# A change to a kernel

A Trainium2 kernel in raw Bass. Each change is traced through the code before it is run; then its result is given, and at the end why.

## The inputs

The reference program's inputs, by name, type and shape:

~~~text
dense_ctx: float32 [2048, 16]
ids: int32 [2048, 40]
tbl_0: float32 [12500, 32]
tbl_1: float32 [12500, 32]
tbl_2: float32 [12500, 32]
tbl_3: float32 [125000, 32]
tbl_4: float32 [1250, 32]
tbl_5: float32 [1250, 32]
tbl_6: float32 [125000, 32]
tbl_7: float32 [12500, 32]
tbl_8: float32 [1250, 32]
tbl_9: float32 [1250, 32]
tbl_10: float32 [125000, 32]
tbl_11: float32 [1250, 32]
tbl_12: float32 [1250, 32]
tbl_13: float32 [1000, 32]
tbl_14: float32 [12500, 32]
tbl_15: float32 [1000, 32]
tbl_16: float32 [1000, 32]
tbl_17: float32 [125000, 32]
tbl_18: float32 [1000, 32]
tbl_19: float32 [12500, 32]
tbl_20: float32 [1000, 32]
tbl_21: float32 [1000, 32]
tbl_22: float32 [12500, 32]
tbl_23: float32 [1000, 32]
tbl_24: float32 [12500, 32]
tbl_25: float32 [1000, 32]
tbl_26: float32 [1250, 32]
tbl_27: float32 [125000, 32]
tbl_28: float32 [12500, 32]
tbl_29: float32 [12500, 32]
tbl_30: float32 [1000, 32]
tbl_31: float32 [12500, 32]
tbl_32: float32 [12500, 32]
tbl_33: float32 [1000, 32]
tbl_34: float32 [12500, 32]
tbl_35: float32 [125000, 32]
tbl_36: float32 [1000, 32]
tbl_37: float32 [1250, 32]
tbl_38: float32 [1250, 32]
tbl_39: float32 [12500, 32]
W_top1: float32 [796, 512]
b_top1: float32 [512]
W_top2: float32 [512, 256]
b_top2: float32 [256]
W_top3: float32 [256, 1]
L0_rec_bilinear_matrices: float32 [780, 32, 32]
~~~

## The kernel

This version passes the check below.

~~~python
from contextlib import ExitStack
import concourse.bass as bass
from concourse import mybir
F32, BF16, I32 = mybir.dt.float32, mybir.dt.bfloat16, mybir.dt.int32
ALU, ACT = mybir.AluOpType, mybir.ActivationFunctionType
P = 128
BATCH, FIELDS, D, DENSE = 2048, 40, 32, 16
HID1, HID2 = 512, 256
BLK = 256
NB = BATCH // BLK
BT = BLK // P
GF = P // D
NG = FIELDS // GF
DMA = 16
def plan():
    units = []
    for G in range(NG):
        for a in range(G):
            units.append((G, a, [[(0, GF, GF * a + k)] for k in range(GF)]))
        i = GF * G
        one = [(0, 1, i + 3), (1, 2, i), (2, 3, i), (3, 4, i + 1)]
        two = [(0, 2, None), (2, 3, i + 1), (3, 4, i + 2)]
        units.append((G, G, [one, two]))
    if len(units) % 2:
        units[0:1] = [(0, 0, [c]) for c in units[0][2]]
    return units
UNITS = plan()
NU = len(UNITS)
FIRST_CHUNK = [sum(len(c) for _, _, c in UNITS[:u]) for u in range(NU + 1)]
CHUNKS = FIRST_CHUNK[NU]
LAST_UNIT_OF = [max(u for u in range(NU) if UNITS[u][0] == G) for G in range(NG)]
FIRST_UNIT_OF = [min(u for u in range(NU) if UNITS[u][0] == G) for G in range(NG)]
LAST_USE_OF = [max(u for u in range(NU) if UNITS[u][1] == g) for g in range(NG)]
SPAN = 8
ZCH = 4 * SPAN
ZT = -(-CHUNKS // ZCH)
H1T, H2T = HID1 // P, HID2 // P
HJ = H1T + H2T + 1
QUARTERS = P // D
PIECES = [8] + [32] * ((CHUNKS - 8) // 32)
PIECE_AT = [sum(PIECES[:p]) for p in range(len(PIECES) + 1)]
NP = len(PIECES)
WIDE = max(PIECES) // QUARTERS * P
assert PIECE_AT[NP] == CHUNKS and not any(n % QUARTERS for n in PIECES)
RING = 5
LAPS = NG // RING
AHEAD = 4
PRE = 3
TURN_AT = {g: FIRST_UNIT_OF[NG - 1] + 1 + 2 * g for g in range(AHEAD)}
TURN_AT |= {4: 3, 5: 7, 6: 12, 7: 18, 8: 25, 9: 33}
LATE = 6
TURN_FIRST = {g: FIRST_UNIT_OF[g] - (1 if g < LATE else 3) for g in range(1, NG)}
MLP_AT = [2, 3, 4, 5, 6, 7, 8]
def place(c):
    tile, r = divmod(c, ZCH)
    q, o = r % 4, r // 4
    return tile, q, o, o == 0, (o == SPAN - 1 or c + 4 >= CHUNKS)
class Turns:
    def __init__(self, first, last):
        self.high, self.low, self.parts, self.rows = {}, {}, {}, {}
        at = [(g, 0, TURN_FIRST[g]) for g in TURN_FIRST] if first else [(g, 0, TURN_AT[g]) for g in range(AHEAD, NG)]
        if not last:
            at += [(g, 1, TURN_AT[g]) for g in range(AHEAD)]
        for g, ahead, u in at:
            late = first and not ahead and g < LATE
            self.high[u if late else u - PRE] = (g, ahead)
            self.low[u if late else u - PRE + 1] = (g, ahead)
            self.parts[u] = (g, ahead)
            self.rows[u if late else u + 1] = (g, ahead)
def tower(nc, ids, dense, tables, m_wide, w1, b1, w2, b2, w3, out):
    ctx = ExitStack()
    with ctx:
        def sb(name, shape, dt):
            return ctx.enter_context(nc.sbuf_tensor(name, shape, dt))
        def sem(name):
            return ctx.enter_context(nc.semaphore(name))
        ident = sb("ident", [P, P], F32)
        identb = sb("identb", [P, P], BF16)
        sel = sb("sel", [P, GF * (SPAN - 1) + 32], F32)
        pass1 = sb("pass1", [P, CHUNKS, P], BF16)
        pass2 = sb("pass2", [P, CHUNKS, P], BF16)
        m_in = sb("m_in", [P, 2, WIDE], F32)
        m_parts = sb("m_parts", [P, 2, 3, WIDE], BF16)
        m_split = nc.dram_tensor("m_split", (NP, P, 3, WIDE), BF16, kind="Internal").ap()
        w1_sb = sb("w1_sb", [P, ZT, HID1], F32)
        w2_sb = sb("w2_sb", [P, H1T, HID2], F32)
        w3_sb = sb("w3_sb", [P, H2T], F32)
        b1_sb = sb("b1_sb", [P, H1T], F32)
        b2_sb = sb("b2_sb", [P, H2T], F32)
        idx_first = sb("idx_first", [P, BT, FIELDS], I32)
        idx = sb("idx", [P, LAPS, BT, FIELDS // LAPS], I32)
        rows = sb("rows", [P, RING, BT, P], F32)
        rest = sb("rest", [P, 2, BT, P], F32)
        parts = sb("parts", [P, 2, BT * GF, 4, D], BF16)
        xparts = sb("xparts", [P, FIELDS, BLK], BF16)
        xcols = sb("xcols", [P, NG, BLK], F32)
        prod = sb("prod", [P, 2, GF, BLK], F32)
        dpad = sb("dpad", [P, BT, 32], F32)
        z = sb("z", [P, ZT, BLK], F32)
        h1 = sb("h1", [P, H1T, BLK], F32)
        h2 = sb("h2", [P, H2T, BLK], F32)
        y = sb("y", [1, BLK], F32)
        Y = [ctx.enter_context(nc.psum_tensor(f"Y{k}", [P, GF, BLK], F32)) for k in range(2)]
        Z = [ctx.enter_context(nc.psum_tensor(f"Z{k}", [P, 512], F32)) for k in range(2)]
        turn = ctx.enter_context(nc.psum_tensor("turn", [P, 512], F32))
        H = ctx.enter_context(nc.psum_tensor("H", [P, 512], F32))
        turnb = turn[:, :].bitcast(BF16)
        s_zero = sem("s_zero")
        s_const = sem("s_const")
        s_idx_first = sem("s_idx_first")
        s_idx = [sem(f"s_idx{k}") for k in range(LAPS)]
        s_begun = sem("s_begun")
        s_rows = [sem(f"s_rows{k}") for k in range(RING)]
        s_hi = sem("s_hi")
        s_rest = sem("s_rest")
        s_mid = sem("s_mid")
        s_parts = sem("s_parts")
        s_turned = sem("s_turned")
        s_cols = sem("s_cols")
        s_y = sem("s_y")
        s_prod = sem("s_prod")
        s_z = sem("s_z")
        s_zs = sem("s_zs")
        s_h = sem("s_h")
        s_hs = sem("s_hs")
        s_min = [sem(f"s_min{k}") for k in range(2)]
        s_mh = sem("s_mh")
        s_mr = sem("s_mr")
        s_mm = sem("s_mm")
        s_ml = sem("s_ml")
        s_ms = [sem(f"s_ms{k}") for k in range(2)]
        s_m = [sem(f"s_m{p}") for p in range(NP)]
        s_w = sem("s_w")
        s_dense = sem("s_dense")
        s_out = sem("s_out")
        block = ctx.enter_context(nc.Block())
        def some(value):
            return not isinstance(value, int) or value > 0
        def rows_by(n, g):
            return (n * LAPS + g // RING + 1) * GF * BT * DMA
        def pieces_at(u):
            return [u + 2] if 0 <= u + 2 < NP else []
        @block.sync
        def _(sp):
            def load_idx(n, lap):
                if not isinstance(n, int):
                    for k in range(RING):
                        sp.wait_ge(s_rows[k], rows_by(n - 1, lap * RING + k))
                w = FIELDS // LAPS
                src = ids.rearrange("(n t p) f -> p n t f", t=BT, p=P)
                if isinstance(n, int):
                    src = src[:, n, :, lap * w:(lap + 1) * w]
                else:
                    src = src[:, bass.ds(n, 1), :, lap * w:(lap + 1) * w].rearrange("p n t f -> p (n t) f")
                sp.dma_start(idx[:, lap, :, :], src).then_inc(s_idx[lap], DMA)
            def load_dense(n):
                if some(n * ZT):
                    sp.wait_ge(s_z, n * ZT)
                src = dense.rearrange("(n t p) f -> p n t f", t=BT, p=P)
                if isinstance(n, int):
                    src = src[:, n, :, :]
                else:
                    src = src[:, bass.ds(n, 1), :, :].rearrange("p n t f -> p (n t) f")
                sp.dma_start(dpad[:, :, 32 - DENSE:32], src).then_inc(s_dense, DMA)
            def store(n):
                sp.wait_ge(s_hs, (n + 1) * HJ)
                dst = out.rearrange("(n b) o -> n (b o)", b=BLK)
                if isinstance(n, int):
                    dst = dst[n:n + 1, :]
                else:
                    dst = dst[bass.ds(n, 1), :]
                sp.dma_start(dst, y[:, :]).then_inc(s_out, DMA)
            sp.dma_start(idx_first[:, :, :], ids[0:BLK, :].rearrange("(t p) f -> p t f", p=P)).then_inc(s_idx_first, DMA)
            for lap in range(LAPS):
                load_idx(1, lap)
            sp.wait_ge(s_const, 1)
            def load_piece(p):
                w = PIECES[p] // QUARTERS * P
                at = PIECE_AT[p] // QUARTERS * P
                sp.dma_start(m_in[:, p % 2, 0:w], m_wide[:, at:at + w]).then_inc(s_min[p % 2], DMA)
            load_piece(0)
            load_piece(1)
            load_dense(0)
            for p in range(NP):
                w = PIECES[p] // QUARTERS * P
                sp.wait_ge(s_ml, p + 1)
                sp.dma_start(m_split[p, :, :, 0:w], m_parts[:, p % 2, :, 0:w]).then_inc(s_ms[p % 2], DMA)
                if p + 2 < NP:
                    load_piece(p + 2)
                sp.wait_ge(s_ms[p % 2], (p // 2 + 1) * DMA)
                for weights, row, part in ((pass1, 0, 0), (pass2, 0, 1), (pass1, 1, 0), (pass2, 1, 1),
                                           (pass1, 2, 0), (pass2, 2, 1), (pass1, 3, 2)):
                    dst = weights[D * row:D * (row + 1), PIECE_AT[p]:PIECE_AT[p + 1], :]
                    sp.dma_start(dst.rearrange("d (q c) n -> d q (c n)", q=QUARTERS),
                                 m_split[p, :, part, 0:w].rearrange("(q d) n -> d q n", d=D)).then_inc(s_m[p], DMA)
                if p == 3:
                    sp.dma_start(w1_sb[:, :, :], w1.rearrange("(t p) n -> p t n", p=P)).then_inc(s_w, DMA)
                    sp.dma_start(w2_sb[:, :, :], w2.rearrange("(t p) n -> p t n", p=P)).then_inc(s_w, DMA)
                    sp.dma_start(w3_sb[:, :], w3).then_inc(s_w, DMA)
                    sp.dma_start(b1_sb[:, :], b1).then_inc(s_w, DMA)
                    sp.dma_start(b2_sb[:, :], b2).then_inc(s_w, DMA)
            load_dense(1)
            with sp.Fori(0, NB - 2) as n:
                load_idx(n + 2, 0)
                store(n)
                load_idx(n + 2, 1)
                load_dense(n + 2)
            store(NB - 2)
            store(NB - 1)
            sp.wait_ge(s_out, NB * DMA)
        @block.gpsimd
        def _(pool):
            pool.memset(ident[:, :], 0.0).then_inc(s_zero, 1)
            pool.memset(identb[:, :], 0.0).then_inc(s_zero, 1)
            pool.memset(sel[:, :], 0.0).then_inc(s_zero, 1)
            pool.memset(dpad[:, :, 0:32 - DENSE], 0.0).then_inc(s_zero, 1)
            pool.wait_ge(s_zero, 4)
            for m in (ident, identb):
                pool.affine_select(out=m[:, :], in_=m[:, :], compare_op=ALU.not_equal, fill=1.0, base=0,
                                   pattern=[[-1, P]], channel_multiplier=1).then_inc(s_zero, 1)
            for s in range(GF):
                c = GF * (SPAN - 1) + s
                pool.wait_ge(s_zero, 6 + s)
                pool.memset(sel[D * s:D * (s + 1), c:c + 1], 1.0).then_inc(s_zero, 1)
            pool.wait_ge(s_zero, 6 + GF)
            pool.engine_nop().then_inc(s_const, 1)
            def gather(n):
                for lap in range(LAPS):
                    if isinstance(n, int):
                        pool.wait_ge(s_idx_first, DMA)
                    else:
                        pool.wait_ge(s_idx[lap], n * DMA)
                    for k in range(RING):
                        g = lap * RING + k
                        if some(2 * (n * NG + g - RING + 1)):
                            pool.wait_ge(s_turned, 2 * (n * NG + g - RING + 1))
                        pool.sem_inc(s_begun, 1)
                        for f in range(GF):
                            for t in range(BT):
                                at = GF * g + f if isinstance(n, int) else GF * k + f
                                which = idx_first[:, t, at:at + 1] if isinstance(n, int) else idx[:, lap, t, at:at + 1]
                                pool.indirect_dma_start(
                                    out=rows[:, k, t, D * f:D * (f + 1)], out_offset=None,
                                    in_=tables[GF * g + f],
                                    in_offset=bass.IndirectOffsetOnAxis(ap=which, axis=0),
                                ).then_inc(s_rows[k], DMA)
            gather(0)
            with pool.Fori(1, NB) as n:
                gather(n)
        @block.tensor
        def _(pe):
            def multiply(n, u, first):
                G, a, chunks = UNITS[u]
                if some(n * NU + u - 1):
                    pe.wait_ge(s_prod, n * NU + u - 1)
                pe.wait_ge(s_cols, 2 * (n * NG + a) + 1)
                for k, chunk in enumerate(chunks):
                    c = FIRST_CHUNK[u] + k
                    if first and c in PIECE_AT:
                        p = PIECE_AT.index(c)
                        pe.wait_ge(s_m[p], 7 * DMA)
                    for s0, s1, i in chunk:
                        x = xparts[:, GF * a if i is None else i, :]
                        last = pe.matmul(Y[u % 2][D * s0:D * s1, k, :], pass1[:, c, D * s0:D * s1], x,
                                         start=True, stop=i is None)
                    for s0, s1, i in chunk:
                        if i is not None:
                            last = pe.matmul(Y[u % 2][D * s0:D * s1, k, :], pass2[0:96, c, D * s0:D * s1],
                                             xparts[0:96, i, :], start=False, stop=True)
                last.then_inc(s_y, 1)
            def add_up(n, u):
                pe.wait_ge(s_prod, n * NU + u + 1)
                for k in range(len(UNITS[u][2])):
                    c = FIRST_CHUNK[u] + k
                    tile, q, o, start, stop = place(c)
                    final = tile == ZT - 1
                    bank = H if final else Z[tile % 2]
                    if c == ZCH * tile:
                        if final:
                            if some(n * HJ):
                                pe.wait_ge(s_hs, n * HJ)
                        elif tile < 2:
                            if some(n * ZT - ZT + tile + 5):
                                pe.wait_ge(s_zs, n * ZT - ZT + tile + 5)
                        else:
                            pe.wait_ge(s_zs, n * ZT + tile - 1)
                    last = pe.matmul(bank[32 * q:32 * q + 32, 0:BLK],
                                     sel[:, GF * (SPAN - 1 - o):GF * (SPAN - 1 - o) + 32],
                                     prod[:, u % 2, k, :], start=start, stop=stop)
                    if c % ZCH == ZCH - 1 or c == CHUNKS - 1:
                        last.then_inc(s_z, 1)
                    if final and q == 3 and start:
                        pe.wait_ge(s_dense, (n + 1) * DMA)
                        for t in range(BT):
                            pe.matmul(H[96:P, t * P:(t + 1) * P], dpad[:, t, :], ident[:, :],
                                      start=False, stop=False, skip_group_check=True)
            def turn_parts(n, g):
                gg = n * NG + g
                if some(2 * gg):
                    pe.wait_ge(s_cols, 2 * gg)
                pe.wait_ge(s_parts, gg + 1)
                for f in range(GF):
                    for t in range(BT):
                        last = pe.transpose(turnb[:, f * BLK + t * P:f * BLK + (t + 1) * P],
                                            parts[:, g % 2, t * GF + f, :, :].rearrange("p a d -> p (a d)"),
                                            identb[:, :])
                last.then_inc(s_turned, 1)
            def turn_rows(n, g):
                pe.wait_ge(s_cols, 2 * (n * NG + g) + 1)
                for t in range(BT):
                    last = pe.transpose(turn[:, t * P:(t + 1) * P], rows[:, g % RING, t, :], ident[:, :])
                last.then_inc(s_turned, 1)
            def mlp(n, j):
                if j == 0:
                    pe.wait_ge(s_zs, (n + 1) * ZT)
                else:
                    pe.wait_ge(s_hs, n * HJ + j)
                if j < H1T:
                    steps = [(w1_sb[:, k, j * P:(j + 1) * P], z[:, k, :]) for k in range(ZT)]
                elif j < H1T + H2T:
                    m = j - H1T
                    steps = [(w2_sb[:, k, m * P:(m + 1) * P], h1[:, k, :]) for k in range(H1T)]
                else:
                    steps = [(w3_sb[:, k:k + 1], h2[:, k, :]) for k in range(H2T)]
                for k, (w, x) in enumerate(steps):
                    last = pe.matmul(H[0:w.shape[1], 0:BLK], w, x, start=k == 0, stop=k == len(steps) - 1)
                last.then_inc(s_h, 1)
            def one_block(n, first, last):
                turns = Turns(first, last)
                for u in range(NU):
                    multiply(n, u, first)
                    if u:
                        add_up(n, u - 1)
                    elif not first:
                        add_up(n - 1, NU - 1)
                    if u in turns.parts:
                        g, ahead = turns.parts[u]
                        turn_parts(n + ahead, g)
                    if u in turns.rows:
                        g, ahead = turns.rows[u]
                        turn_rows(n + ahead, g)
                    if u in MLP_AT and not first:
                        mlp(n - 1, MLP_AT.index(u))
            pe.wait_ge(s_const, 1)
            turn_parts(0, 0)
            turn_rows(0, 0)
            one_block(0, True, False)
            pe.wait_ge(s_w, 5 * DMA)
            with pe.Fori(1, NB - 1) as n:
                one_block(n, False, False)
            one_block(NB - 1, False, True)
            add_up(NB - 1, NU - 1)
            for j in range(HJ):
                mlp(NB - 1, j)
        @block.scalar
        def _(act):
            def high(n, g):
                gg = n * NG + g
                act.wait_ge(s_rows[g % RING], rows_by(n, g))
                if some(2 * gg - 3):
                    act.wait_ge(s_turned, 2 * gg - 3)
                src = rows[:, g % RING, :, :].rearrange("p t (f d) -> p (t f) d", d=D)
                for a in (0, 3):
                    last = act.activation(parts[:, g % 2, :, a, :], src, ACT.Copy)
                last.then_inc(s_hi, 1)
            def middle(n, g):
                act.wait_ge(s_rest, n * NG + g + 1)
                act.activation(parts[:, g % 2, :, 1, :],
                               rest[:, g % 2, :, :].rearrange("p t (f d) -> p (t f) d", d=D),
                               ACT.Copy).then_inc(s_mid, 1)
            def save_parts(n, g):
                act.wait_ge(s_turned, 2 * (n * NG + g) + 1)
                if some(n * NU - NU + LAST_USE_OF[g] + 1):
                    act.wait_ge(s_y, n * NU - NU + LAST_USE_OF[g] + 1)
                act.activation(xparts[:, GF * g:GF * (g + 1), :].rearrange("p f b -> p (f b)"),
                               turnb[:, :], ACT.Copy).then_inc(s_cols, 1)
            def save_rows(n, g):
                act.wait_ge(s_turned, 2 * (n * NG + g) + 2)
                if some(n * NU - NU + LAST_UNIT_OF[g] + 1):
                    act.wait_ge(s_prod, n * NU - NU + LAST_UNIT_OF[g] + 1)
                act.activation(xcols[:, g, :], turn[:, 0:BLK], ACT.Copy).then_inc(s_cols, 1)
            def save_z(n, tile):
                act.wait_ge(s_z, n * ZT + tile + 1)
                if tile < ZT - 1:
                    if some(n * HJ - HJ + H1T):
                        act.wait_ge(s_h, n * HJ - HJ + H1T)
                bank = H if tile == ZT - 1 else Z[tile % 2]
                act.activation(z[:, tile, :], bank[:, 0:BLK], ACT.Copy).then_inc(s_zs, 1)
            def save_h(n, j):
                act.wait_ge(s_h, n * HJ + j + 1)
                if j < H1T:
                    act.activation(h1[:, j, :], H[:, 0:BLK], ACT.Relu, bias=b1_sb[:, j:j + 1]).then_inc(s_hs, 1)
                elif j < H1T + H2T:
                    m = j - H1T
                    act.activation(h2[:, m, :], H[:, 0:BLK], ACT.Relu, bias=b2_sb[:, m:m + 1]).then_inc(s_hs, 1)
                else:
                    if some(n * DMA):
                        act.wait_ge(s_out, n * DMA)
                    act.activation(y[:, :], H[0:1, 0:BLK], ACT.Copy).then_inc(s_hs, 1)
            def tiles_done(u):
                return [t for t in range(ZT) if FIRST_CHUNK[u] < min(ZCH * (t + 1), CHUNKS) <= FIRST_CHUNK[u + 1]]
            def pieces(u):
                for p in pieces_at(u):
                    w = PIECES[p] // QUARTERS * P
                    act.wait_ge(s_min[p % 2], (p // 2 + 1) * DMA)
                    if p >= 2:
                        act.wait_ge(s_ms[p % 2], p // 2 * DMA)
                    act.activation(m_parts[:, p % 2, 0, 0:w], m_in[:, p % 2, 0:w], ACT.Copy).then_inc(s_mh, 1)
                    act.wait_ge(s_mr, p + 1)
                    act.activation(m_parts[:, p % 2, 1, 0:w], m_in[:, p % 2, 0:w], ACT.Copy).then_inc(s_mm, 1)
            def one_block(n, first, last):
                turns = Turns(first, last)
                for u in range(NU):
                    if first:
                        pieces(u)
                    if u in turns.high:
                        g, ahead = turns.high[u]
                        high(n + ahead, g)
                        middle(n + ahead, g)
                    if u:
                        for t in tiles_done(u - 1):
                            save_z(n, t)
                    elif not first:
                        save_z(n - 1, ZT - 1)
                    if u in turns.parts:
                        g, ahead = turns.parts[u]
                        save_parts(n + ahead, g)
                    if u in turns.rows:
                        g, ahead = turns.rows[u]
                        save_rows(n + ahead, g)
                    if u in MLP_AT and not first:
                        save_h(n - 1, MLP_AT.index(u))
            pieces(-2)
            pieces(-1)
            high(0, 0)
            middle(0, 0)
            save_parts(0, 0)
            save_rows(0, 0)
            one_block(0, True, False)
            act.wait_ge(s_w, 5 * DMA)
            with act.Fori(1, NB - 1) as n:
                one_block(n, False, False)
            one_block(NB - 1, False, True)
            save_z(NB - 1, ZT - 1)
            for j in range(HJ):
                save_h(NB - 1, j)
        @block.vector
        def _(dve):
            def left(n, g):
                dve.wait_ge(s_hi, n * NG + g + 1)
                dve.tensor_tensor(rest[:, g % 2, :, :].rearrange("p t (f d) -> p (t f) d", d=D),
                                  rows[:, g % RING, :, :].rearrange("p t (f d) -> p (t f) d", d=D),
                                  parts[:, g % 2, :, 0, :], ALU.subtract).then_inc(s_rest, 1)
            def low(n, g):
                dve.wait_ge(s_mid, n * NG + g + 1)
                dve.tensor_tensor(parts[:, g % 2, :, 2, :],
                                  rest[:, g % 2, :, :].rearrange("p t (f d) -> p (t f) d", d=D),
                                  parts[:, g % 2, :, 1, :], ALU.subtract).then_inc(s_parts, 1)
            def products(n, u):
                G, _, chunks = UNITS[u]
                k = len(chunks)
                dve.wait_ge(s_y, n * NU + u + 1)
                dve.wait_ge(s_cols, 2 * (n * NG + G) + 2)
                dve.tensor_tensor(prod[:, u % 2, 0:k, :], Y[u % 2][:, 0:k, :],
                                  xcols[:, G:G + 1, :].to_broadcast([P, k, BLK]), ALU.mult).then_inc(s_prod, 1)
            def pieces(u):
                for p in pieces_at(u):
                    w = PIECES[p] // QUARTERS * P
                    raw = m_in[:, p % 2, 0:w]
                    dve.wait_ge(s_mh, p + 1)
                    dve.tensor_tensor(raw, raw, m_parts[:, p % 2, 0, 0:w], ALU.subtract).then_inc(s_mr, 1)
                    dve.wait_ge(s_mm, p + 1)
                    dve.tensor_tensor(m_parts[:, p % 2, 2, 0:w], raw, m_parts[:, p % 2, 1, 0:w],
                                      ALU.subtract).then_inc(s_ml, 1)
            def one_block(n, first, last):
                turns = Turns(first, last)
                for u in range(NU):
                    if first:
                        pieces(u)
                    products(n, u)
                    if u in turns.high:
                        g, ahead = turns.high[u]
                        left(n + ahead, g)
                    if u in turns.low:
                        g, ahead = turns.low[u]
                        low(n + ahead, g)
            pieces(-2)
            pieces(-1)
            left(0, 0)
            low(0, 0)
            one_block(0, True, False)
            with dve.Fori(1, NB - 1) as n:
                one_block(n, False, False)
            one_block(NB - 1, False, True)
def kernel(**inputs):
    import numpy as np
    import concourse.bacc as bacc
    from concourse.bass_utils import run_bass_kernel_spmd
    def pair(i, j):
        return i * (2 * FIELDS - i - 1) // 2 + j - i - 1
    bil = np.asarray(inputs["L0_rec_bilinear_matrices"])
    m_rows = np.zeros((D, CHUNKS, GF, D), bil.dtype)
    top1 = np.asarray(inputs["W_top1"])
    w1 = np.zeros((ZT * P, HID1), top1.dtype)
    for u, (G, _, chunks) in enumerate(UNITS):
        for k, chunk in enumerate(chunks):
            c = FIRST_CHUNK[u] + k
            tile, q, o, _, _ = place(c)
            for s0, s1, i in chunk:
                for s in range(s0, s1):
                    j = GF * G + s
                    if i is not None:
                        at = pair(min(i, j), max(i, j))
                        m_rows[:, c, s, :] = bil[at] if i < j else bil[at].T
                        w1[tile * P + 32 * q + GF * o + s] = top1[at]
    m_wide = np.concatenate([
        m_rows[:, a:b].reshape(D, QUARTERS, -1).transpose(1, 0, 2).reshape(P, -1)
        for a, b in zip(PIECE_AT, PIECE_AT[1:])], axis=1)
    pairs = FIELDS * (FIELDS - 1) // 2
    w1[ZT * P - DENSE:] = top1[pairs:]
    nc = bacc.Bacc("TRN2", target_bir_lowering=False, num_devices=1)
    arrays = {}
    def give(name, a):
        a = np.ascontiguousarray(a)
        arrays[name] = a
        return nc.dram_tensor(name, a.shape, mybir.dt.from_np(a.dtype), kind="ExternalInput").ap()
    args = [
        give("ids", inputs["ids"]), give("dense_ctx", inputs["dense_ctx"]),
        [give(f"tbl_{f}", inputs[f"tbl_{f}"]) for f in range(FIELDS)],
        give("m_wide", m_wide), give("w1", w1),
        give("b1", np.asarray(inputs["b_top1"]).reshape(H1T, P).T), give("w2", inputs["W_top2"]),
        give("b2", np.asarray(inputs["b_top2"]).reshape(H2T, P).T),
        give("w3", np.asarray(inputs["W_top3"]).reshape(H2T, P).T),
        nc.dram_tensor("out_0", (BATCH, 1), F32, kind="ExternalOutput").ap(),
    ]
    tower(nc, *args)
    r = run_bass_kernel_spmd(nc, [arrays], core_ids=[0])
    return r.results[0]["out_0"]
~~~

## The check

Each version is built for the chip and then run in the instruction-level simulator with its race detector on. The run must end, and the outputs must be finite and agree with the reference within bounds. A version can fail by a data race, a semaphore race, a deadlock, NaN or inf, wrong values, a read of memory that it has not written, or a refusal by the build. The simulator fills memory that was never written with NaN and refuses most reads of bytes that still belong to an earlier tile.

## Change 1, to the kernel above

~~~diff
--- before.py
+++ after.py
@@ -44,29 +44,23 @@
 assert PIECE_AT[NP] == CHUNKS and not any(n % QUARTERS for n in PIECES)
 RING = 5
 LAPS = NG // RING
-AHEAD = 4
-PRE = 3
-TURN_AT = {g: FIRST_UNIT_OF[NG - 1] + 1 + 2 * g for g in range(AHEAD)}
-TURN_AT |= {4: 3, 5: 7, 6: 12, 7: 18, 8: 25, 9: 33}
-LATE = 6
-TURN_FIRST = {g: FIRST_UNIT_OF[g] - (1 if g < LATE else 3) for g in range(1, NG)}
-MLP_AT = [2, 3, 4, 5, 6, 7, 8]
+LAG = 2
+PRODS = 4
+AHEAD = 5
+TURN_AT = {0: 43, 1: 46, 2: 48, 3: 50, 4: 52, 5: 1, 6: 6, 7: 11, 8: 18, 9: 26}
+TURN_FIRST = {g: FIRST_UNIT_OF[g] - (1 if g < 6 else 4) for g in range(1, NG)}
+MLP_AT = [3, 4, 5, 6, 7, 8, 9]
+STORE_AT = 10
+assert NU % PRODS == 0
 def place(c):
     tile, r = divmod(c, ZCH)
     q, o = r % 4, r // 4
     return tile, q, o, o == 0, (o == SPAN - 1 or c + 4 >= CHUNKS)
-class Turns:
-    def __init__(self, first, last):
-        self.high, self.low, self.parts, self.rows = {}, {}, {}, {}
-        at = [(g, 0, TURN_FIRST[g]) for g in TURN_FIRST] if first else [(g, 0, TURN_AT[g]) for g in range(AHEAD, NG)]
-        if not last:
-            at += [(g, 1, TURN_AT[g]) for g in range(AHEAD)]
-        for g, ahead, u in at:
-            late = first and not ahead and g < LATE
-            self.high[u if late else u - PRE] = (g, ahead)
-            self.low[u if late else u - PRE + 1] = (g, ahead)
-            self.parts[u] = (g, ahead)
-            self.rows[u if late else u + 1] = (g, ahead)
+def turns_in(first, last):
+    at = {u: (g, 0) for g, u in TURN_FIRST.items()} if first else {TURN_AT[g]: (g, 0) for g in range(AHEAD, NG)}
+    if not last:
+        at |= {TURN_AT[g]: (g, 1) for g in range(AHEAD)}
+    return at
 def tower(nc, ids, dense, tables, m_wide, w1, b1, w2, b2, w3, out):
     ctx = ExitStack()
     with ctx:
@@ -75,12 +69,12 @@
         def sem(name):
             return ctx.enter_context(nc.semaphore(name))
         ident = sb("ident", [P, P], F32)
-        identb = sb("identb", [P, P], BF16)
         sel = sb("sel", [P, GF * (SPAN - 1) + 32], F32)
         pass1 = sb("pass1", [P, CHUNKS, P], BF16)
         pass2 = sb("pass2", [P, CHUNKS, P], BF16)
         m_in = sb("m_in", [P, 2, WIDE], F32)
-        m_parts = sb("m_parts", [P, 2, 3, WIDE], BF16)
+        shared = sb("shared", [P, 3 * WIDE], F32)
+        m_parts = shared[:, :].bitcast(BF16).rearrange("p (k a n) -> p k a n", k=2, a=3)
         m_split = nc.dram_tensor("m_split", (NP, P, 3, WIDE), BF16, kind="Internal").ap()
         w1_sb = sb("w1_sb", [P, ZT, HID1], F32)
         w2_sb = sb("w2_sb", [P, H1T, HID2], F32)
@@ -90,33 +84,35 @@
         idx_first = sb("idx_first", [P, BT, FIELDS], I32)
         idx = sb("idx", [P, LAPS, BT, FIELDS // LAPS], I32)
         rows = sb("rows", [P, RING, BT, P], F32)
-        rest = sb("rest", [P, 2, BT, P], F32)
-        parts = sb("parts", [P, 2, BT * GF, 4, D], BF16)
+        rest = sb("rest", [P, 2, BLK], F32)
+        parts = sb("parts", [P, 2, 3, BLK], BF16)
+        x_split = nc.dram_tensor("x_split", (NG, P, 3, BLK), BF16, kind="Internal").ap()
         xparts = sb("xparts", [P, FIELDS, BLK], BF16)
         xcols = sb("xcols", [P, NG, BLK], F32)
-        prod = sb("prod", [P, 2, GF, BLK], F32)
+        prod = sb("prod", [P, PRODS, GF, BLK], F32)
         dpad = sb("dpad", [P, BT, 32], F32)
         z = sb("z", [P, ZT, BLK], F32)
-        h1 = sb("h1", [P, H1T, BLK], F32)
-        h2 = sb("h2", [P, H2T, BLK], F32)
+        h1 = shared[:, 0:H1T * BLK].rearrange("p (k b) -> p k b", k=H1T)
+        h2 = shared[:, H1T * BLK:(H1T + H2T) * BLK].rearrange("p (k b) -> p k b", k=H2T)
         y = sb("y", [1, BLK], F32)
         Y = [ctx.enter_context(nc.psum_tensor(f"Y{k}", [P, GF, BLK], F32)) for k in range(2)]
         Z = [ctx.enter_context(nc.psum_tensor(f"Z{k}", [P, 512], F32)) for k in range(2)]
         turn = ctx.enter_context(nc.psum_tensor("turn", [P, 512], F32))
         H = ctx.enter_context(nc.psum_tensor("H", [P, 512], F32))
-        turnb = turn[:, :].bitcast(BF16)
         s_zero = sem("s_zero")
         s_const = sem("s_const")
         s_idx_first = sem("s_idx_first")
         s_idx = [sem(f"s_idx{k}") for k in range(LAPS)]
         s_begun = sem("s_begun")
         s_rows = [sem(f"s_rows{k}") for k in range(RING)]
+        s_turned = sem("s_turned")
+        s_cols = sem("s_cols")
         s_hi = sem("s_hi")
         s_rest = sem("s_rest")
         s_mid = sem("s_mid")
         s_parts = sem("s_parts")
-        s_turned = sem("s_turned")
-        s_cols = sem("s_cols")
+        s_xs = [sem(f"s_xs{k}") for k in range(2)]
+        s_x = [sem(f"s_x{k}") for k in range(2)]
         s_y = sem("s_y")
         s_prod = sem("s_prod")
         s_z = sem("s_z")
@@ -143,7 +139,7 @@
         @block.sync
         def _(sp):
             def load_idx(n, lap):
-                if not isinstance(n, int):
+                if some(n * 1 - 1):
                     for k in range(RING):
                         sp.wait_ge(s_rows[k], rows_by(n - 1, lap * RING + k))
                 w = FIELDS // LAPS
@@ -162,6 +158,19 @@
                 else:
                     src = src[:, bass.ds(n, 1), :, :].rearrange("p n t f -> p (n t) f")
                 sp.dma_start(dpad[:, :, 32 - DENSE:32], src).then_inc(s_dense, DMA)
+            def spread(n, g):
+                gg = n * NG + g
+                sp.wait_ge(s_parts, gg + 1)
+                lap = n * (NG // 2) + g // 2
+                if some(lap):
+                    sp.wait_ge(s_x[g % 2], lap * 4 * DMA)
+                sp.dma_start(x_split[g, :, :, :], parts[:, g % 2, :, :]).then_inc(s_xs[g % 2], DMA)
+                if some(n * NU - NU + LAST_USE_OF[g] + 1):
+                    sp.wait_ge(s_y, n * NU - NU + LAST_USE_OF[g] + 1)
+                sp.wait_ge(s_xs[g % 2], (lap + 1) * DMA)
+                for row, part in enumerate((0, 1, 2, 0)):
+                    sp.dma_start(xparts[D * row:D * (row + 1), GF * g:GF * (g + 1), :],
+                                 x_split[g, :, part, :].rearrange("(f d) b -> d f b", d=D)).then_inc(s_x[g % 2], DMA)
             def store(n):
                 sp.wait_ge(s_hs, (n + 1) * HJ)
                 dst = out.rearrange("(n b) o -> n (b o)", b=BLK)
@@ -178,10 +187,7 @@
                 w = PIECES[p] // QUARTERS * P
                 at = PIECE_AT[p] // QUARTERS * P
                 sp.dma_start(m_in[:, p % 2, 0:w], m_wide[:, at:at + w]).then_inc(s_min[p % 2], DMA)
-            load_piece(0)
-            load_piece(1)
-            load_dense(0)
-            for p in range(NP):
+            def place_piece(p):
                 w = PIECES[p] // QUARTERS * P
                 sp.wait_ge(s_ml, p + 1)
                 sp.dma_start(m_split[p, :, :, 0:w], m_parts[:, p % 2, :, 0:w]).then_inc(s_ms[p % 2], DMA)
@@ -193,36 +199,51 @@
                     dst = weights[D * row:D * (row + 1), PIECE_AT[p]:PIECE_AT[p + 1], :]
                     sp.dma_start(dst.rearrange("d (q c) n -> d q (c n)", q=QUARTERS),
                                  m_split[p, :, part, 0:w].rearrange("(q d) n -> d q n", d=D)).then_inc(s_m[p], DMA)
-                if p == 3:
-                    sp.dma_start(w1_sb[:, :, :], w1.rearrange("(t p) n -> p t n", p=P)).then_inc(s_w, DMA)
-                    sp.dma_start(w2_sb[:, :, :], w2.rearrange("(t p) n -> p t n", p=P)).then_inc(s_w, DMA)
-                    sp.dma_start(w3_sb[:, :], w3).then_inc(s_w, DMA)
-                    sp.dma_start(b1_sb[:, :], b1).then_inc(s_w, DMA)
-                    sp.dma_start(b2_sb[:, :], b2).then_inc(s_w, DMA)
-            load_dense(1)
-            with sp.Fori(0, NB - 2) as n:
-                load_idx(n + 2, 0)
-                store(n)
-                load_idx(n + 2, 1)
-                load_dense(n + 2)
-            store(NB - 2)
+            def one_block(n, first, last):
+                turns = turns_in(first, last)
+                for u in range(NU):
+                    if first:
+                        for p in pieces_at(u):
+                            place_piece(p)
+                    if u in turns:
+                        g, ahead = turns[u]
+                        spread(n + ahead, g)
+                        if g in (RING, NG - 1) and not first and not last:
+                            load_idx(n + 1, g // RING if g == NG - 1 else 0)
+                    if u == LAG + 1 and not first:
+                        load_dense(n)
+                    if u == STORE_AT and not first:
+                        store(n - 1)
+            load_piece(0)
+            load_piece(1)
+            load_dense(0)
+            place_piece(0)
+            place_piece(1)
+            spread(0, 0)
+            sp.dma_start(w1_sb[:, :, :], w1.rearrange("(t p) n -> p t n", p=P)).then_inc(s_w, DMA)
+            sp.dma_start(w2_sb[:, :, :], w2.rearrange("(t p) n -> p t n", p=P)).then_inc(s_w, DMA)
+            sp.dma_start(w3_sb[:, :], w3).then_inc(s_w, DMA)
+            sp.dma_start(b1_sb[:, :], b1).then_inc(s_w, DMA)
+            sp.dma_start(b2_sb[:, :], b2).then_inc(s_w, DMA)
+            one_block(0, True, False)
+            with sp.Fori(1, NB - 1) as n:
+                one_block(n, False, False)
+            one_block(NB - 1, False, True)
             store(NB - 1)
             sp.wait_ge(s_out, NB * DMA)
         @block.gpsimd
         def _(pool):
             pool.memset(ident[:, :], 0.0).then_inc(s_zero, 1)
-            pool.memset(identb[:, :], 0.0).then_inc(s_zero, 1)
             pool.memset(sel[:, :], 0.0).then_inc(s_zero, 1)
             pool.memset(dpad[:, :, 0:32 - DENSE], 0.0).then_inc(s_zero, 1)
-            pool.wait_ge(s_zero, 4)
-            for m in (ident, identb):
-                pool.affine_select(out=m[:, :], in_=m[:, :], compare_op=ALU.not_equal, fill=1.0, base=0,
-                                   pattern=[[-1, P]], channel_multiplier=1).then_inc(s_zero, 1)
+            pool.wait_ge(s_zero, 3)
+            pool.affine_select(out=ident[:, :], in_=ident[:, :], compare_op=ALU.not_equal, fill=1.0, base=0,
+                               pattern=[[-1, P]], channel_multiplier=1).then_inc(s_zero, 1)
             for s in range(GF):
                 c = GF * (SPAN - 1) + s
-                pool.wait_ge(s_zero, 6 + s)
+                pool.wait_ge(s_zero, 4 + s)
                 pool.memset(sel[D * s:D * (s + 1), c:c + 1], 1.0).then_inc(s_zero, 1)
-            pool.wait_ge(s_zero, 6 + GF)
+            pool.wait_ge(s_zero, 4 + GF)
             pool.engine_nop().then_inc(s_const, 1)
             def gather(n):
                 for lap in range(LAPS):
@@ -232,8 +253,8 @@
                         pool.wait_ge(s_idx[lap], n * DMA)
                     for k in range(RING):
                         g = lap * RING + k
-                        if some(2 * (n * NG + g - RING + 1)):
-                            pool.wait_ge(s_turned, 2 * (n * NG + g - RING + 1))
+                        if some(n * NG + g - RING + 1):
+                            pool.wait_ge(s_turned, n * NG + g - RING + 1)
                         pool.sem_inc(s_begun, 1)
                         for f in range(GF):
                             for t in range(BT):
@@ -253,7 +274,7 @@
                 G, a, chunks = UNITS[u]
                 if some(n * NU + u - 1):
                     pe.wait_ge(s_prod, n * NU + u - 1)
-                pe.wait_ge(s_cols, 2 * (n * NG + a) + 1)
+                pe.wait_ge(s_x[a % 2], (n * (NG // 2) + a // 2 + 1) * 4 * DMA)
                 for k, chunk in enumerate(chunks):
                     c = FIRST_CHUNK[u] + k
                     if first and c in PIECE_AT:
@@ -286,7 +307,7 @@
                             pe.wait_ge(s_zs, n * ZT + tile - 1)
                     last = pe.matmul(bank[32 * q:32 * q + 32, 0:BLK],
                                      sel[:, GF * (SPAN - 1 - o):GF * (SPAN - 1 - o) + 32],
-                                     prod[:, u % 2, k, :], start=start, stop=stop)
+                                     prod[:, u % PRODS, k, :], start=start, stop=stop)
                     if c % ZCH == ZCH - 1 or c == CHUNKS - 1:
                         last.then_inc(s_z, 1)
                     if final and q == 3 and start:
@@ -294,19 +315,10 @@
                         for t in range(BT):
                             pe.matmul(H[96:P, t * P:(t + 1) * P], dpad[:, t, :], ident[:, :],
                                       start=False, stop=False, skip_group_check=True)
-            def turn_parts(n, g):
-                gg = n * NG + g
-                if some(2 * gg):
-                    pe.wait_ge(s_cols, 2 * gg)
-                pe.wait_ge(s_parts, gg + 1)
-                for f in range(GF):
-                    for t in range(BT):
-                        last = pe.transpose(turnb[:, f * BLK + t * P:f * BLK + (t + 1) * P],
-                                            parts[:, g % 2, t * GF + f, :, :].rearrange("p a d -> p (a d)"),
-                                            identb[:, :])
-                last.then_inc(s_turned, 1)
             def turn_rows(n, g):
-                pe.wait_ge(s_cols, 2 * (n * NG + g) + 1)
+                if some(n * NG + g):
+                    pe.wait_ge(s_cols, n * NG + g)
+                pe.wait_ge(s_rows[g % RING], rows_by(n, g))
                 for t in range(BT):
                     last = pe.transpose(turn[:, t * P:(t + 1) * P], rows[:, g % RING, t, :], ident[:, :])
                 last.then_inc(s_turned, 1)
@@ -326,59 +338,45 @@
                     last = pe.matmul(H[0:w.shape[1], 0:BLK], w, x, start=k == 0, stop=k == len(steps) - 1)
                 last.then_inc(s_h, 1)
             def one_block(n, first, last):
-                turns = Turns(first, last)
+                turns = turns_in(first, last)
                 for u in range(NU):
                     multiply(n, u, first)
-                    if u:
-                        add_up(n, u - 1)
+                    if u >= LAG:
+                        add_up(n, u - LAG)
                     elif not first:
-                        add_up(n - 1, NU - 1)
-                    if u in turns.parts:
-                        g, ahead = turns.parts[u]
-                        turn_parts(n + ahead, g)
-                    if u in turns.rows:
-                        g, ahead = turns.rows[u]
+                        add_up(n - 1, NU + u - LAG)
+                    if u in turns:
+                        g, ahead = turns[u]
                         turn_rows(n + ahead, g)
                     if u in MLP_AT and not first:
                         mlp(n - 1, MLP_AT.index(u))
             pe.wait_ge(s_const, 1)
-            turn_parts(0, 0)
             turn_rows(0, 0)
             one_block(0, True, False)
             pe.wait_ge(s_w, 5 * DMA)
             with pe.Fori(1, NB - 1) as n:
                 one_block(n, False, False)
             one_block(NB - 1, False, True)
-            add_up(NB - 1, NU - 1)
+            for u in range(NU - LAG, NU):
+                add_up(NB - 1, u)
             for j in range(HJ):
                 mlp(NB - 1, j)
         @block.scalar
         def _(act):
-            def high(n, g):
-                gg = n * NG + g
-                act.wait_ge(s_rows[g % RING], rows_by(n, g))
-                if some(2 * gg - 3):
-                    act.wait_ge(s_turned, 2 * gg - 3)
-                src = rows[:, g % RING, :, :].rearrange("p t (f d) -> p (t f) d", d=D)
-                for a in (0, 3):
-                    last = act.activation(parts[:, g % 2, :, a, :], src, ACT.Copy)
-                last.then_inc(s_hi, 1)
-            def middle(n, g):
-                act.wait_ge(s_rest, n * NG + g + 1)
-                act.activation(parts[:, g % 2, :, 1, :],
-                               rest[:, g % 2, :, :].rearrange("p t (f d) -> p (t f) d", d=D),
-                               ACT.Copy).then_inc(s_mid, 1)
-            def save_parts(n, g):
-                act.wait_ge(s_turned, 2 * (n * NG + g) + 1)
-                if some(n * NU - NU + LAST_USE_OF[g] + 1):
-                    act.wait_ge(s_y, n * NU - NU + LAST_USE_OF[g] + 1)
-                act.activation(xparts[:, GF * g:GF * (g + 1), :].rearrange("p f b -> p (f b)"),
-                               turnb[:, :], ACT.Copy).then_inc(s_cols, 1)
             def save_rows(n, g):
-                act.wait_ge(s_turned, 2 * (n * NG + g) + 2)
+                act.wait_ge(s_turned, n * NG + g + 1)
                 if some(n * NU - NU + LAST_UNIT_OF[g] + 1):
                     act.wait_ge(s_prod, n * NU - NU + LAST_UNIT_OF[g] + 1)
                 act.activation(xcols[:, g, :], turn[:, 0:BLK], ACT.Copy).then_inc(s_cols, 1)
+            def high(n, g):
+                act.wait_ge(s_cols, n * NG + g + 1)
+                lap = n * (NG // 2) + g // 2
+                if some(lap):
+                    act.wait_ge(s_xs[g % 2], lap * DMA)
+                act.activation(parts[:, g % 2, 0, :], xcols[:, g, :], ACT.Copy).then_inc(s_hi, 1)
+            def middle(n, g):
+                act.wait_ge(s_rest, n * NG + g + 1)
+                act.activation(parts[:, g % 2, 1, :], rest[:, g % 2, :], ACT.Copy).then_inc(s_mid, 1)
             def save_z(n, tile):
                 act.wait_ge(s_z, n * ZT + tile + 1)
                 if tile < ZT - 1:
@@ -409,33 +407,30 @@
                     act.wait_ge(s_mr, p + 1)
                     act.activation(m_parts[:, p % 2, 1, 0:w], m_in[:, p % 2, 0:w], ACT.Copy).then_inc(s_mm, 1)
             def one_block(n, first, last):
-                turns = Turns(first, last)
+                turns = turns_in(first, last)
                 for u in range(NU):
                     if first:
                         pieces(u)
-                    if u in turns.high:
-                        g, ahead = turns.high[u]
-                        high(n + ahead, g)
+                    if u - 1 in turns:
+                        g, ahead = turns[u - 1]
                         middle(n + ahead, g)
-                    if u:
-                        for t in tiles_done(u - 1):
+                    if u >= LAG:
+                        for t in tiles_done(u - LAG):
                             save_z(n, t)
                     elif not first:
-                        save_z(n - 1, ZT - 1)
-                    if u in turns.parts:
-                        g, ahead = turns.parts[u]
-                        save_parts(n + ahead, g)
-                    if u in turns.rows:
-                        g, ahead = turns.rows[u]
+                        for t in tiles_done(NU + u - LAG):
+                            save_z(n - 1, t)
+                    if u in turns:
+                        g, ahead = turns[u]
                         save_rows(n + ahead, g)
+                        high(n + ahead, g)
                     if u in MLP_AT and not first:
                         save_h(n - 1, MLP_AT.index(u))
             pieces(-2)
             pieces(-1)
+            save_rows(0, 0)
             high(0, 0)
             middle(0, 0)
-            save_parts(0, 0)
-            save_rows(0, 0)
             one_block(0, True, False)
             act.wait_ge(s_w, 5 * DMA)
             with act.Fori(1, NB - 1) as n:
@@ -448,20 +443,18 @@
         def _(dve):
             def left(n, g):
                 dve.wait_ge(s_hi, n * NG + g + 1)
-                dve.tensor_tensor(rest[:, g % 2, :, :].rearrange("p t (f d) -> p (t f) d", d=D),
-                                  rows[:, g % RING, :, :].rearrange("p t (f d) -> p (t f) d", d=D),
-                                  parts[:, g % 2, :, 0, :], ALU.subtract).then_inc(s_rest, 1)
+                dve.tensor_tensor(rest[:, g % 2, :], xcols[:, g, :], parts[:, g % 2, 0, :],
+                                  ALU.subtract).then_inc(s_rest, 1)
             def low(n, g):
                 dve.wait_ge(s_mid, n * NG + g + 1)
-                dve.tensor_tensor(parts[:, g % 2, :, 2, :],
-                                  rest[:, g % 2, :, :].rearrange("p t (f d) -> p (t f) d", d=D),
-                                  parts[:, g % 2, :, 1, :], ALU.subtract).then_inc(s_parts, 1)
+                dve.tensor_tensor(parts[:, g % 2, 2, :], rest[:, g % 2, :], parts[:, g % 2, 1, :],
+                                  ALU.subtract).then_inc(s_parts, 1)
             def products(n, u):
                 G, _, chunks = UNITS[u]
                 k = len(chunks)
                 dve.wait_ge(s_y, n * NU + u + 1)
-                dve.wait_ge(s_cols, 2 * (n * NG + G) + 2)
-                dve.tensor_tensor(prod[:, u % 2, 0:k, :], Y[u % 2][:, 0:k, :],
+                dve.wait_ge(s_cols, n * NG + G + 1)
+                dve.tensor_tensor(prod[:, u % PRODS, 0:k, :], Y[u % 2][:, 0:k, :],
                                   xcols[:, G:G + 1, :].to_broadcast([P, k, BLK]), ALU.mult).then_inc(s_prod, 1)
             def pieces(u):
                 for p in pieces_at(u):
@@ -473,17 +466,17 @@
                     dve.tensor_tensor(m_parts[:, p % 2, 2, 0:w], raw, m_parts[:, p % 2, 1, 0:w],
                                       ALU.subtract).then_inc(s_ml, 1)
             def one_block(n, first, last):
-                turns = Turns(first, last)
+                turns = turns_in(first, last)
                 for u in range(NU):
                     if first:
                         pieces(u)
                     products(n, u)
-                    if u in turns.high:
-                        g, ahead = turns.high[u]
+                    if u - 1 in turns:
+                        g, ahead = turns[u - 1]
+                        low(n + ahead, g)
+                    if u in turns:
+                        g, ahead = turns[u]
                         left(n + ahead, g)
-                    if u in turns.low:
-                        g, ahead = turns.low[u]
-                        low(n + ahead, g)
             pieces(-2)
             pieces(-1)
             left(0, 0)
~~~

### Trace

1. Hunks in order.
 - Constants: `LAG`, `PRODS`, `STORE_AT`, new `TURN_AT`/`TURN_FIRST`/`MLP_AT`; `turns_in` replaces `Turns`.
 - Buffers: `identb` and `turnb` go; `shared` carries `m_parts`, `h1`, `h2`; `parts`/`rest` take a new layout; `x_split` in DRAM; `prod` has 4 slots.
 - Semaphores: `s_xs[2]`, `s_x[2]` new; `s_cols`, `s_turned` count once per group.
 - SP: `spread`, `place_piece`, per-unit `one_block`; `load_idx`, `load_dense`, `store` move.
 - Pool: three memsets, one select, new `s_turned` threshold.
 - PE: waits on `s_x` and `s_rows`; `turn_parts` goes; `add_up` lags by 2.
 - ACT/DVE: split `xcols` instead of `rows`.

2. Constants. Units: 55, odd, so unit 0 is split and NU=56; 56%4=0. FIRST_UNIT_OF = 0,2,4,7,11,16,22,29,37,46; LAST_USE_OF[g]=46+g. CHUNKS=200, ZT=7, HJ=7, NP=7. TURN_FIRST = 1,3,6,10,15,18,25,33,42. With 43,46,48,50,52 no key collides. Groups go in order 0..9 across blocks.

3. SBUF in bytes per partition: ident 512, sel 240, pass1+pass2 102400, m_in 8192, shared 12288, w1 14336, w2 4096, w3+b1+b2 32, idx_first+idx 640, rows 5120, rest 2048, parts 3072, xparts 20480, xcols 10240, prod 16384, dpad 256, z 7168, y 1024. The total is 208528, against about 208 KiB (the Trainium skill, SBUF page). It leaves about 4,300 bytes; small padding on 23 tensors fits. PSUM stays at 2+2+1+1+1+1 = 8 banks.

4. `shared`: 3072 fp32 = 6144 bf16 = 2*3*1024, so the view is exact. h1 takes bytes 0-4095 and h2 4096-6143, all in slot 0 of `m_parts`. Can `save_h(0,0)` overwrite bytes that piece 6's DMA still reads? SP does `sp.wait_ge(s_ms[p % 2], (p // 2 + 1) * DMA)` = 64, then issues the `s_m[6]` DMAs. PE waits `s_m[6]` at chunk 168 in block 0, and later mlp increments `s_h`, for which `save_h` waits. The DVE write of part 2 is behind `s_ml` in the same chain. Ordered.

5. Pool constants: 3 memsets, select makes 4, waits 4+s for s=0..3, final wait 8; 3+1+4=8. Closes.

6. Rows ring. Gather of gg waits `s_turned` >= gg-4, meaning gg-5 is transposed. PE is now the only reader of `rows`, and it waits for the full `rows_by(n, g)` first. The next 128 increments on that slot start only after that, so no partial counts mix.

7. Turn bank. `turn_rows` waits `s_cols` >= gg, so the previous group was copied out. `save_rows` waits `s_turned` gg+1 and `s_prod` (n-1)*56+LAST_UNIT_OF+1. For (n+1,4) at u=52 this is n*56+16, long past. For (n,9) at u=26 it is n*56, past. The old DVE read of `xcols` by `left` is ordered too: `middle` waited on `s_rest`.

8. `parts` and `rest` slots. `high` waits `s_xs[g%2]` >= lap*16, so the DMA out of that slot has landed. That DMA waited on `s_parts`, which follows `low` of g-2, so `rest` and part 2 are also free. Inside a group: `s_hi`, `s_rest`, `s_mid`, `s_parts` chain every producer to its reader. `left` reads `xcols` written before `s_hi`.

9. `spread` counts. lap = 5n+g//2 numbers the groups of one parity. Each starts by waiting `s_x` >= lap*64, so all four DMAs before it have landed; then `s_xs` >= (lap+1)*16 before `x_split` is read. The skill's DMA page warns that DMAs on one queue are not ordered and that two in flight on one semaphore can fill each other's count. Here PE waits the full (5n+a//2+1)*64 and the next four cannot start earlier. The same wait protects `x_split[g]` from its next write.

10. Are `xparts` bytes overwritten while PE reads them? `sp.wait_ge(s_y, n * NU - NU + LAST_USE_OF[g] + 1)`: (n+1,0) waits n*56+47, unit 46 done; (n+1,5) waits n*56+52. Every unit reading group g has a=g, so LAST_USE_OF covers it. Row map: `(0, 1, 2, 0)` gives high, middle, low, high as the former four columns did. Source "(f d) b -> d f b" is [32,4,256], equal to the target; partitions lie in dim 0.

11. Deadlock at the start. SP: piece 0, piece 1, spread(0,0), u=0 piece 2, u=1 piece 3 then spread(0,1). That last one needs `low(0,1)`, which DVE issues at u=2 behind piece 4 and products(0,2). Piece 4 needs load_piece(4), issued in place_piece(2), and `s_ms[0]` >= 32, from the same call. Products(0,2) needs multiply(0,2): x0, chunks 2-5 of piece 0. Both are available. PE unit 3 is the first needing x1. Next, spread(0,2) at u=3 needs piece 6, loaded by place_piece(4) at u=2, and products(0,4): a=0, piece 1, `s_cols` 3. Fine. Groups 3, 4 and 5 turn at 6, 10 and 15; x is needed at 10, 15 and 21, while `low` needs only products 7, 11 and 16.

12. Deadlock in the steady block. SP at u=43 holds until unit 46, which needs only block n's x0 and xcols[9] from u=26. ACT at u=50 waits for spread(n+1,1)'s first DMA, which needs SP past unit 46. At 52 it needs unit 47 done; at u=1 of the next block, unit 48. PE reaches all without that ACT step: `multiply` in 46..48 depends on DVE products, and DVE's `left`/`low` there belong to groups 0-2. No cycle. Adjacent turns 42 and 43 in block 0: ACT does middle(9) then save_rows(1,0), DVE low(9) then left(1,0), matching orders.

13. `prod` slots. products(u) waits `s_y` u+1; multiply(u) follows add_up(u-3) on PE, and matmuls complete in program order (the skill's TensorE page). The slot's last reader is add_up(u-4), finished. Y[u%2] is still held by `s_prod` >= u-1.

14. Lagged sums. Chunk 192 (unit 53) starts H at u=55, waiting `s_hs` n*7; last mlp is at u=9. Unit 54, with dense at chunk 195, runs at u=0 of the next block, unit 55 at u=1, mlp at u=3 after `s_zs`. ACT saves tile 5 at u=55 and tile 6 at u=1. Z reuse waits tile-2, or tiles 4 and 5 of the former block. The tail runs add_up 54 and 55, then save_z(7,6).

15. SP moves. load_dense(n) at u=3 waits `s_z` 7n, reached at PE u=1; it serves add_up(n,54) a block later; 8 loads total. store(n-1) at u=10 follows save_h at u=9; 7 in blocks plus one final makes 128. load_idx: prelude block 1, loop n=1..6 loads 2..7, after rows of that lap in block n have landed. Lap 1 loads behind g=9 at u=26, before gather(n+1,5), which itself needs the u=43 turn. Closes.

16. Weighing: no fault was found. The riskiest access is the write of `xparts` by four DMAs in `spread` while PE works on unit 47 onward; it is closed by `sp.wait_ge(s_y, n * NU - NU + LAST_USE_OF[g] + 1)` and the full-count `s_x` wait. Next is `h1` over `m_parts`, closed by the `s_m[6]` chain. The forecast is a pass, with residual risk in the long cross-engine wait order.

Verdict before the run: it passes the check (chance of passing: 88 in 100).

### Result

The version passed the check.

## Why change 1 passed

A near version deadlocked:

~~~text
DeadlockException: Deadlock detected!
simulate(): machine quiescent with 6 timeline(s) still parked — deadlock:
  Core 0: PE waits for ACT, ACT waits for PE.
  The program has branches, so an instruction said to be still to come may never run.
  Core 0: PE is stuck at I-1834 (EventSemaphore, just before kernel.py:323): s_cols (Sem112) is 9 and must be >= 10. ACT I-4325 (Activation, kernel.py:370) would add 1, but comes 1 instruction after I-4324, where ACT is stuck; 19 more instructions would add to it.
[cut]
~~~

From that version to this one:

~~~diff
--- before.py
+++ after.py
@@ -49,5 +49,5 @@
 AHEAD = 5
 TURN_AT = {0: 43, 1: 46, 2: 48, 3: 50, 4: 52, 5: 1, 6: 6, 7: 11, 8: 18, 9: 26}
-TURN_FIRST = {g: FIRST_UNIT_OF[g] - (1 if g < 6 else 3) for g in range(1, NG)}
+TURN_FIRST = {g: FIRST_UNIT_OF[g] - (1 if g < 6 else 4) for g in range(1, NG)}
 MLP_AT = [3, 4, 5, 6, 7, 8, 9]
 STORE_AT = 10
~~~

The easiest place to break is the new `turns_in`. It keys a dict by unit and merges `at |= {TURN_AT[g]: (g, 1) for g in range(AHEAD)}`, so in block 0 a next-block turn silently replaces any turn already on that unit. `FIRST_UNIT_OF[9]` is 46. With `(1 if g < 6 else 4)`, group 9 turns at unit 42, and `TURN_AT[0]` keeps unit 43. The block 0 keys 1, 3, 6, 10, 15, 18, 25, 33, 42 and the ahead keys 43, 46, 48, 50, 52 are all distinct, so all ten groups of block 0 are turned.

The near version had `else 3`, which puts group 9 on unit 43. `(0, 1)` then overwrites `(9, 0)` on every engine that calls `turns_in`. Only groups 0 to 8 raise `s_cols`, giving 9, while `turn_rows(1, 0)` waits for `n * NG + g` = 10. The message prints exactly that: `s_cols (Sem112) is 9 and must be >= 10`. ACT I-4324 is likely the `s_turned` >= 11 wait of `save_rows(1, 0)`, which PE cannot meet while it is stuck.

The deciding rule is Python's dict merge, read from the code together with the semaphore counts. The message confirms the count. The other risk, `xparts` rewritten under PE, is held by the `s_y` wait on `LAST_USE_OF[g]` in `spread`.

The trace in hindsight. The forecast was right. Step 2 decided it: it lists the `TURN_FIRST` values and the ahead units 43 to 52 and finds that "no key collides". Step 12 then checks the neighbours 42 and 43. Step 16 ranks `xparts` as riskiest and does not mention how narrowly the keys miss each other.

Step 3 is false in "small padding on 23 tensors": there are 22 SBUF tensors. Its total of 208528 bytes recounts correctly.

The pass settles the doubt of step 3 over space and the doubt of step 16 over cross-engine wait order, in build and simulation only. A run on the chip is not run.

To carry over. When a schedule becomes a dict keyed by step and two lists are merged into it, check that all keys differ in each block variant, the first block included. Then check that every group counted by a semaphore threshold still has its entry.
